# A change to a kernel

A Trainium2 kernel in raw Bass for eight cores. Each change is traced through the code before it is run; then its result is given, and at the end why.

## The inputs

The reference program's inputs, by name, type and shape, before any split over the cores:

~~~text
x: float32 [8, 512, 256]
ctx_1024: float32 [8, 1024, 256]
mask_BxSxS2_if1: int32 [8, 512, 1024]
L0_xattn_w_q: float32 [256, 256]
L0_xattn_b_q: float32 [256]
L0_xattn_w_k: float32 [256, 256]
L0_xattn_b_k: float32 [256]
L0_xattn_w_v: float32 [256, 256]
L0_xattn_b_v: float32 [256]
L0_xattn_w_o: float32 [256, 256]
L0_xattn_b_o: float32 [256]
L0_ffn_w_gate: float32 [704, 256]
L0_ffn_w_up: float32 [704, 256]
L0_ffn_w_down: float32 [256, 704]
~~~

## The kernel

This version passes the check below. Parts that the changes do not touch are left out, as marked.

~~~python
import numpy as np
def build(nc, io):
    from concourse import mybir
    from contextlib import ExitStack
    f32, bf16, i32 = mybir.dt.float32, mybir.dt.bfloat16, mybir.dt.int32
    ALU, ACT, AX = mybir.AluOpType, mybir.ActivationFunctionType, mybir.AxisListType
# ... lines 7 to 13 stand in the diff
    HM = P // DK
    MT = H // HM
# ... lines 16 to 21 stand in the diff
    SETS = G * KT
    RING = 6
    NPROB = 3
    BLK = 16
    I = io["w_gate_up"].shape[1] // DC // 2
    IK = io["w_down"].shape[1] // D
    IP = IK * P
    FINE = ((0, 256), (256, 256), (512, I - 512))
    WIDE = ((0, I // 2), (I // 2, I // 2))
# ... lines 31 to 35 left out
    UNIT = 1.5 * 2.0 ** 22
    QSTEPS = 9
    UNTIE = 1.0 - 2.0 ** -22
    WPIECE = 704
    NWP = DC * 2 * I // WPIECE
# ... lines 41 to 48 stand in the diff
    TAIL = [(("gu", 1, 0), (4, 5)), (("op", 2), (AHEAD[2],)), (("op", 3), (AHEAD[3],)), (("gu", 1, 1), (0, 1)),
            (("th", 0, 0), (7,)), (("th", 0, 1), (6,)), (("th", 0, 2), (7,)), (("dn", 0), (6,)), (("tq", 2), (2,)), (("tq", 3), (3,)),
# ... lines 51 to 60 stand in the diff
    ABS = [st[1:] for st in BY_ACT if st[0] == "abs"]
    FIRST = [st for t in sorted(EARLY) for st in EARLY[t]]
    REDO = [st for t in range(TT) for st in [("op", t), ("tq", t)] + [("gu", t, ch) for ch in range(len(FINE))] + [("th", t, 0), ("th", t, 1), ("dn", t)]]
    F_STEPS = [(0,) + st for st in FIRST] + [(0,) + st for st, _ in TAIL] + [(1,) + st for st in REDO]
    FI = {st: k for k, st in enumerate(F_STEPS)}
# ... lines 66 to 81 left out
    with ExitStack() as ctx:
        def sb(name, shape, dt=f32):
            return ctx.enter_context(nc.sbuf_tensor(name, shape, dt))
        def pb(name, shape, dt=f32):
            return ctx.enter_context(nc.psum_tensor(name, shape, dt))
        def sem(name):
            return ctx.enter_context(nc.semaphore(name))
        ident, ones8, ones = sb("ident", [P, P]), sb("ones8", [HM, P]), sb("ones", [P, 1])
        neghalf, warm = sb("neghalf", [P, 1]), sb("warm", [P, 512], bf16)
# ... lines 91 to 105 stand in the diff
        pk, pq = sb("pk", [HM, MT, 2]), sb("pq", [HM, HALVES, MT])
        bound, diag = sb("bound", [HM, HALVES, MT]), sb("diag", [HM, HALVES, MT, HM])
        bsh = sb("bsh", [P, HALVES, MT, 2])
        v_aug = sb("v_aug", [P, KT, H, DK + 1])
# ... lines 110 to 116 stand in the diff
        g_v = mask_in[:, 0:2, :].rearrange("p t s -> p (t s)").bitcast(f32).rearrange("p (k e) -> p k e", k=KT)
        x2, xq = sb("x2", [P, TT, D]), sb("xq", [P, TT, D])
        y = xn
        hid, qm, xm = sb("hid", [P, TT, IP]), sb("qm", [P, 2, DPIECE]), sb("xm", [P, TH, D])
# ... lines 121 to 126 stand in the diff
        wsc, wrs = (sb(n, [P, (DC * 2 * I + IK * D) // BLK]) for n in ("wsc", "wrs"))
        score = pb("score", [P, RING, 512])
        o_ps, bankM = pb("o_ps", [P, 512]), pb("bankM", [P, 512])
        def f_bank_of(k, n=0):
# ... lines 131 to 138 stand in the diff
        id0, id_ready, head_cut, head_ready, neg_ready, vones_ready, ones_ready, warm_ready, fac_ready, pad_ready = (
            sem(n) for n in ("id0", "id_ready", "head_cut", "head_ready", "neg_ready", "vones_ready",
                             "ones_ready", "warm_ready", "fac_ready", "pad_ready"))
        mv_ready, eps_added, rstd_ready, xn_ready = (sem(n) for n in ("mv_ready", "eps_added", "rstd_ready", "xn_ready"))
        xt_filled, xt_kept = sem("xt_filled"), sem("xt_kept")
        k_filled, k_kept, k_squared = sem("k_filled"), sem("k_kept"), sem("k_squared")
        q_filled, q_squared, q1_squared, qz_ready = (sem(n) for n in ("q_filled", "q_squared", "q1_squared", "qz_ready"))
        k1_filled, k1_kept, k1_squared, xt1_kept = sem("k1_filled"), sem("k1_kept"), sem("k1_squared"), sem("xt1_kept")
        n_filled, n_taken, diag_ready, b_filled, b_ready = (sem(n) for n in ("n_filled", "n_taken", "diag_ready", "b_filled", "b_ready"))
# ... lines 148 to 159 stand in the diff
        y_added, y_stored, y_again, dve_chain, passed = sem("y_added"), sem("y_stored"), sem("y_again"), sem("dve_chain"), sem("passed")
        block = ctx.enter_context(nc.Block())
        def f_freed(eng, k):
            gu = F_STEPS[k][1] == "gu"
            eng.wait_ge(f_taken if gu else f_copied, sum((st[1] == "gu") == gu for st in F_STEPS[:k + 1]))
        def piece(k):
            if k < NWP:
                n, lo, raw, dst = WPIECE, k * WPIECE, wgu_raw, wguT[:].rearrange("p c n -> p (c n)")
# ... lines 168 to 176 left out
        def v_bank(kt):
            whole = o_ps[:] if kt < 2 else score[:, 5, :] if kt < 4 else bankM[:]
            return whole[:, D * (kt % 2):D * (kt % 2 + 1)]
# ... lines 180 to 186 left out
            return eng.value_load(flag_word[0:1, 0:1], min_val=0, max_val=1)
        @block.sync
# ... lines 189 to 198 stand in the diff
                load(wgu_raw[:, cols], io["w_gate_up"][:, cols], wgu_loaded[u])
            load(xres[:, 2:4, :], io["x"][:, 2:4, :], x_loaded[1])
# ... lines 201 to 226 left out
        def _(pool):
# ... lines 228 to 242 left out
            def inv_std(var, out, added, ready, n):
                nc.gpsimd.tensor_scalar(out, var, EPS, None, ALU.add).then_inc(added, 1)
                pool.wait_ge(added, n + 1)
                nc.gpsimd.tensor_tensor(out, out, neghalf[:].to_broadcast([P, out.shape[1]]), ALU.pow).then_inc(ready, 1)
            def scale_weight(k):
                b, nb, raw, _ = piece(k)
                pool.wait_ge(w_rounded, k + 1)
                nc.gpsimd.tensor_tensor(blocks_of(raw), blocks_of(raw), each(wsc[:, b:b + nb]), ALU.mult).then_inc(w_scaled, 1)
# ... lines 251 to 266 stand in the diff
            scale_weight(1)
            pool.wait_ge(xn_ready, TT)
            pool.wait_ge(bo_loaded, 16)
            for t in range(TT):
                nc.gpsimd.tensor_tensor(xres[:, t, :], xres[:, t, :], bo[:], ALU.add).then_inc(xres_ready, 1)
# ... lines 272 to 305 left out
            add_residual(2)
        @block.scalar
# ... lines 308 to 320 stand in the diff
                wide = len(F_BANKS[k]) == 2
                if wide:
                    act.wait_ge(gate_filled, WIDES.index(st) + 1)
# ... lines 324 to 331 stand in the diff
                elif kind == "tq":
                    nc.scalar.copy(xqT[:, t], bank[:, 0:D].rearrange("p (c s) -> p c s", c=DC)).then_inc(f_copied, 1)
                elif kind == "gu":
                    o, n = pieces(st[0], t)[st[3]]
                    if wide:
                        ins = nc.scalar.activation(hid[:, t, o:o + n], bank[:, 0:n], ACT.Silu)
                    else:
                        ins = nc.scalar.activation(hid[:, t, o:o + n], bank[:, 0:n], ACT.Tanh, scale=0.5)
                    ins.then_inc(f_tanh, 1)
# ... lines 341 to 367 stand in the diff
                hf, m = divmod(g, MT)
                act.wait_ge(qk_done, t + 1)
# ... lines 370 to 373 left out
                u = 2 * (s % (RING // 2))
                nc.scalar.activation(prob[:, t % NPROB, 2 * p:2 * p + 2, :], score[:, u:u + 2, :], ACT.Exp, scale=SCALE,
# ... lines 376 to 387 stand in the diff
            with act.If(flag > 0):
                for r in range(H * TT):
                    alone(act, g_shifted, r + 1)
                    nc.scalar.activation(g_prob, g_prob, ACT.Exp, bias=g_max[:, 1:2], scale=SCALE,
                                         accum_out=g_den[:, 0:1]).then_inc(g_exp, 1)
# ... lines 393 to 398 left out
        def _(dve):
            count = [0]
            rounded_to = [0] * (NWP + 2)
            def link(ins):
                count[0] += 1
                ins.then_inc(dve_chain, 1)
                dve.wait_ge(dve_chain, count[0])
            def round_stage(k, v, sc, rs, m, pre):
                if k == 0:
                    return nc.vector.tensor_reduce(sc, blocks_of(v), AX.X, ALU.max, apply_absolute_value=True)
                if k == 1:
                    return nc.vector.tensor_scalar(sc, sc, pre[0], 1e-12, ALU.mult, ALU.max)
                if k == 2:
                    return nc.vector.reciprocal(rs, sc)
                if k == 3:
                    return nc.vector.scalar_tensor_tensor(blocks_of(v), blocks_of(v), pre[1], each(rs), ALU.mult, ALU.mult)
                if k == 4:
                    return nc.vector.tensor_scalar(m.bitcast(i32), v.bitcast(i32), 0x7F800000, None, ALU.bitwise_and)
                if k == 5:
                    return nc.vector.tensor_scalar(m, m, 1.0, MAGIC, ALU.max, ALU.mult)
                if k == 6:
                    return nc.vector.tensor_tensor(v, v, m, ALU.add)
                if k == 7:
                    return nc.vector.tensor_tensor(v, v, m, ALU.subtract)
                return nc.vector.tensor_tensor(blocks_of(v), blocks_of(v), each(sc), ALU.mult)
# ... lines 424 to 458 left out
            def moments(u):
                dve.wait_ge(x_loaded[u], 16)
                for t in (2 * u, 2 * u + 1):
                    ins = nc.vector.bn_stats(stat[:, t, :], xres[:, t, :])
                link(ins)
                for t in (2 * u, 2 * u + 1):
                    ins = nc.vector.bn_aggr(mv[:, t, :], stat[:, t, :])
                ins.then_inc(mv_ready, 1)
            def scaled(u):
                dve.wait_ge(mv_ready, u + 1)
                dve.wait_ge(rstd_ready, u + 1)
                for t in (2 * u, 2 * u + 1):
                    nc.vector.tensor_scalar(xn[:, t, :], xres[:, t, :], mv[:, t, 0:1], rstd[:, t:t + 1],
                                            ALU.subtract, ALU.mult).then_inc(xn_ready, 1)
# ... lines 473 to 485 stand in the diff
                nc.vector.scalar_tensor_tensor(qz[:, m, hf], src, bq[:, m:m + 1], pm[:].unsqueeze(2).to_broadcast([P, PAR, SH]),
                                               ALU.add, ALU.mult).then_inc(qz_ready, 1)
            def square_q1(m):
                dve.wait_ge(qz_ready, 2 + m + 1)
                link(nc.vector.tensor_tensor(qsq[:, 1, m, :], qz[:, m, 1, 0, :], qz[:, m, 1, 1, :], ALU.add))
                nc.vector.tensor_tensor(qsq[:, 1, m, :], qsq[:, 1, m, :], qsq[:, 1, m, :], ALU.mult).then_inc(q1_squared, 1)
            def peak_k(n, m, half, bank):
                dve.wait_ge(n_filled, n)
                nc.vector.tensor_reduce(pk[:, m, half:half + 1], bank[0:HM, :], AX.X, ALU.max).then_inc(n_taken, 1)
            def peak_q(n, hf, bank):
                dve.wait_ge(n_filled, n)
                nc.vector.tensor_reduce(pq[:, hf, :], bank[0:HM, :].rearrange("p (m q) -> p m q", m=MT), AX.X, ALU.max).then_inc(n_taken, 1)
# ... lines 498 to 506 left out
            def shifts(n, hf, ms, bank):
                dve.wait_ge(b_filled, n)
                src = bank[:, 0:HM * len(ms)].rearrange("p (e h) -> p e h", h=4)
                nc.vector.tensor_reduce(bsh[:, hf, ms[0]:ms[-1] + 1, :].rearrange("p m e -> p (m e)"), src, AX.X, ALU.min).then_inc(b_ready, 1)
            def keep_v(kt):
                if kt == 0:
                    dve.wait_ge(bv_loaded, 16)
                    dve.wait_ge(vones_ready, 1)
                dve.wait_ge(v_filled, (2, 2, 4, 4)[kt] if kt < 4 else kt + 1)
                bank = v_bank(kt)
# ... lines 517 to 527 stand in the diff
            def flag_out():
                dve.wait_ge(fl_filled, 1)
                link(nc.vector.tensor_scalar(flag_word[:, 0:1], bankM[0:1, 0:1], 0.5, None, ALU.is_gt))
                nc.vector.tensor_copy(flag_word[:, 1:2], flag_word[:, 0:1]).then_inc(flag_ready, 1)
            def o_step(g):
                hf, m = divmod(g, MT)
# ... lines 534 to 538 left out
                link(nc.vector.tensor_tensor(oc[:].rearrange("p (c a d) -> p a c d", a=PAR, d=DK),
                                             oT[:].rearrange("p (a c r) -> p a c r", a=PAR, r=32)[:, :, :, 0:DK],
                                             oden[:].rearrange("p (a c) -> p a c", a=PAR).unsqueeze(3).to_broadcast([P, PAR, SH // 32, DK]),
                                             ALU.mult))
# ... lines 543 to 569 stand in the diff
                                             apply_absolute_value=True))
                dve.wait_ge(rscale_ready, u + 1)
# ... lines 572 to 592 left out
            def hidden(t, ch, again=0):
# ... lines 594 to 601 left out
                else:
                    link(nc.vector.scalar_tensor_tensor(hg, hg, 1.0, bank[:, 0:n], ALU.add, ALU.mult))
                    nc.vector.scalar_tensor_tensor(hg, hg, 0.5, bank[:, n:2 * n], ALU.mult, ALU.mult).then_inc(f_taken, 1)
            def hidden_again(t):
                b0 = D // BLK
                tiles = []
                for ch, (lo, n) in enumerate(FINE):
                    f_freed(dve, FI[(1, "gu", t, ch)])
                    hi = lo + n
# ... lines 611 to 643 stand in the diff
                done = [0]
# ... lines 645 to 698 left out
            nc.vector.memset(ones8[:], 1.0).then_inc(ones_ready, 1)
# ... lines 700 to 727 stand in the diff
            weight((0, 1), 3, 4)
# ... lines 729 to 768 left out
            o_step(2)
# ... lines 770 to 806 stand in the diff
        @block.tensor
# ... lines 808 to 816 stand in the diff
                    for t in range(TH):
                        pe.wait_ge(xn_ready, TH * hf + t + 1)
                        ins = nc.tensor.transpose(bank[:, SH * c + P * t:SH * c + P * (t + 1)], xn[:, TH * hf + t, c * P:(c + 1) * P], ident[:])
                ins.then_inc(xt_filled, 1)
# ... lines 821 to 831 stand in the diff
            def bounds(n, hf, ms, bank):
                pe.wait_ge(diag_ready, n)
                mm(bank[:, 0:HM * len(ms)], ones8[:], diag[:, hf, ms[0]:ms[-1] + 1, :].rearrange("p m h -> p (m h)")).then_inc(b_filled, 1)
            def qk(t):
# ... lines 836 to 853 stand in the diff
                             qz[rows, m, hf].rearrange("p a q -> p (a q)"))
                ins.then_inc(qk_done, 1)
            def pv(t):
                g, kt = divmod(t, KT)
                hf, m = divmod(g, MT)
# ... lines 859 to 868 left out
            def f_step(st):
# ... lines 870 to 879 left out
                        pe.wait_ge(o_free, G)
# ... lines 881 to 894 stand in the diff
                        ins = nc.tensor.transpose(bank[:, j * P:(j + 1) * P], xq[:, t, j * P:(j + 1) * P], ident[:])
# ... lines 896 to 971 left out
            def side(t, slot):
# ... lines 973 to 989 stand in the diff
                        pe.wait_ge(flagcol_ready, 1)
# ... lines 991 to 997 stand in the diff
                    bounds(2, 0, (1,), bankM)
# ... lines 999 to 1016 left out
                        f_step((0,) + st)
# ... lines 1018 to 1049 stand in the diff
                    qk(t)
                    side(t, 0)
# ... lines 1052 to 1068 left out
def chunked(w):
    k, n = w.shape
    return np.ascontiguousarray(w.reshape(k // 128, 128, n).transpose(1, 0, 2))
def laid_out(i):
# ... lines 1073 to 1076 left out
    shared = {"w_gate_up": blocks(gate_up), "w_down": blocks(filled)}
    for n in "vo":
# ... lines 1079 to 1085 stand in the diff
    for c in range(i["x"].shape[0]):
# ... lines 1087 to 1093 stand in the diff
    import concourse.bacc as bacc
    from concourse import mybir
# ... lines 1096 to 1098 left out
    io = {name: nc.dram_tensor(name, a.shape, mybir.dt.from_np(a.dtype), kind="ExternalInput").ap()
# ... lines 1100 to 1104 left out
~~~

## The check

Each version is built for the chip and then run in the instruction-level simulator with its race detector on. The run must end, and the outputs must be finite and agree with the reference within bounds. A version can fail by a data race, a semaphore race, a deadlock, NaN or inf, wrong values, a read of memory that it has not written, or a refusal by the build. The simulator fills memory that was never written with NaN and refuses most reads of bytes that still belong to an earlier tile.

## Change 1, to the kernel above

~~~diff
--- before.py
+++ after.py
@@ -7,7 +7,7 @@
     P = 128
     TT, D = io["x"].shape[1:]
     S = TT * P
-    S2 = io["ctx"].shape[3] * 2
+    S2 = io["ctx"].shape[3] * io["ctx"].shape[1]
     H, DK = 16, 16
     KT = S2 // P
     DC = D // P
@@ -16,6 +16,7 @@
     PAR = 2
     GH = P // 32
     HALVES = 2
+    QUARTERS = 4
     TH = TT // HALVES
     SH = S // HALVES
     G = HALVES * MT
@@ -41,8 +42,9 @@
     DPIECE = IK * D // 2
     WARM = 16
     BANKM = 7
-    EARLY = {17: [("op", 0)], 18: [("op", 1)], 21: [("tq", 0)], 22: [("tq", 1)], 25: [("gu", 0, 0)], 27: [("gu", 0, 1)], 29: [("gu", 0, 2)]}
+    EARLY = {17: [("op", 0)], 18: [("op", 1)], 22: [("tq", 0)], 23: [("tq", 1)], 25: [("gu", 0, 0)], 27: [("gu", 0, 1)], 29: [("gu", 0, 2)]}
     FLAG_AT = 24
+    LOOKS = {8: 0, 10: 1, 17: 2, 18: 3}
     AHEAD = {2: 2, 3: 3}
     def pieces(again, t):
         return FINE if again or t == 0 else WIDE
@@ -51,10 +53,10 @@
             (("gu", 2, 0), (4, 5)), (("gu", 2, 1), (0, 1)), (("gu", 3, 0), (2, 3)), (("th", 1, 0), (7,)), (("th", 1, 1), (6,)),
             (("dn", 1), (4,)), (("gu", 3, 1), (6, 7)), (("th", 2, 0), (5,)), (("th", 2, 1), (0,)), (("dn", 2), (1,)),
             (("th", 3, 0), (2,)), (("th", 3, 1), (3,)), (("dn", 3), (4,))]
-    BY_ACT = [("abs", 0, 2), ("gu", 1, 0), ("op", 2), ("op", 3), ("gu", 1, 1), ("th", 0, 0), ("th", 0, 1), ("th", 0, 2),
-              ("absx", 2), ("absx", 3), ("dn", 0), ("tq", 2), ("tq", 3), ("abs", 1, 0), ("abs", 1, 1), ("gu", 2, 0), ("gu", 2, 1), ("abs", 2, 0),
-              ("gu", 3, 0), ("th", 1, 0), ("th", 1, 1), ("abs", 2, 1), ("dn", 1), ("gu", 3, 1), ("abs", 3, 0), ("th", 2, 0), ("th", 2, 1),
-              ("abs", 3, 1), ("dn", 2), ("th", 3, 0), ("th", 3, 1), ("dn", 3)]
+    BY_ACT = [("gu", 1, 0), ("less", 2), ("op", 2), ("less", 3), ("op", 3), ("gu", 1, 1), ("th", 0, 0), ("th", 0, 1), ("th", 0, 2),
+              ("absx", 2), ("absx", 3), ("dn", 0), ("tq", 2), ("tq", 3), ("abs", 1, 0, 2), ("gu", 2, 0), ("gu", 2, 1),
+              ("gu", 3, 0), ("th", 1, 0), ("th", 1, 1), ("abs", 2, 0, 2), ("abs", 3, 0, 1), ("dn", 1), ("gu", 3, 1), ("th", 2, 0), ("th", 2, 1),
+              ("abs", 3, 1, 2), ("dn", 2), ("th", 3, 0), ("th", 3, 1), ("dn", 3)]
     BY_POOL = [(0, 0), (0, 1), (0, 2), (1, 0), (1, 1), (2, 0), (2, 1), (3, 0)]
     BY_DVE = [(3, 1)]
     ADDED = [0, 1, 2]
@@ -91,15 +93,14 @@
         primed = sb("primed", [P, 1])
         headsum, pm = sb("headsum", [P, HM], bf16), sb("pm", [P, PAR])
         bv, bo = sb("bv", [P, D]), sb("bo", [P, D])
-        wk_in, wq_in = sb("wk_in", [P, DC * D + MT]), sb("wq_in", [P, DC * D + MT])
-        wkT, wqT = (w[:, 0:DC * D].rearrange("p (c n) -> p c n", c=DC) for w in (wk_in, wq_in))
-        bk, bq = wk_in[:, DC * D:DC * D + MT], wq_in[:, DC * D:DC * D + MT]
+        wk_in, wq_in = sb("wk_in", [P, MT, DC * P + 1]), sb("wq_in", [P, MT, DC * P + 1])
+        bk, bq = wk_in[:, :, DC * P], wq_in[:, :, DC * P]
         wvT, woT = sb("wvT", [P, DC, D]), sb("woT", [P, DC, D])
         wgu_raw, wguT = sb("wgu_raw", [P, DC * 2 * I]), sb("wguT", [P, DC, 2 * I])
         wd_raw, wdT = sb("wd_raw", [P, IK * D]), sb("wdT", [P, IK, D])
         xres, xn = sb("xres", [P, TT, D]), sb("xn", [P, TT, D])
         stat, mv, rstd = sb("stat", [P, TT, 6]), sb("mv", [P, TT, 2]), sb("rstd", [P, TT])
-        xT, cT = sb("xT", [P, HALVES, DC, SH]), sb("cT", [P, 2, DC, 512])
+        xT, cT = sb("xT", [P, HALVES, DC, SH]), sb("cT", [P, QUARTERS, DC, S2 // QUARTERS])
         kT = sb("kT", [P, MT, S2])
         qz = sb("qz", [P, MT, HALVES, PAR, SH])
         ksq, qsq = sb("ksq", [P, MT, S2], bf16), sb("qsq", [P, HALVES, MT, SH], bf16)
@@ -110,7 +111,7 @@
         prob = sb("prob", [P, NPROB, GH, 512])
         oT, oden, oc = sb("oT", [P, 512]), sb("oden", [P, 16]), sb("oc", [P, SH])
         on = sb("on", [P, MT, S])
-        mask_in, lows = sb("mask_in", [P, TT, S2], i32), sb("lows", [P, S2], i32)
+        mask_in, zeros = sb("mask_in", [P, TT, S2], i32), sb("zeros", [P, TT])
         flags, flagcol, flag_word = sb("flags", [P, 4]), sb("flagcol", [P, 1]), sb("flag_word", [1, 2], i32)
         g_mask, g_keep, g_prob, g_probT = (prob[:, k // 2, 2 * (k % 2):2 * (k % 2) + 2, :].rearrange("p a s -> p (a s)") for k in range(4))
         g_max, g_den = sb("g_max", [P, 2]), sb("g_den", [P, 2])
@@ -121,6 +122,7 @@
         fm, fx = sb("fm", [P, 2, IP], bf16), sb("fx", [P, TH, D], bf16)
         hqT, xqT = sb("hqT", [P, TT, IK, P]), sb("xqT", [P, TT, DC, P])
         stat2, mv2 = sb("stat2", [P, TT, 6]), sb("mv2", [P, TT, 2])
+        negmean = sb("negmean", [P, TT])
         rstd2, rscale, rfac = sb("rstd2", [P, TT]), sb("rscale", [P, TT, 2]), sb("rfac", [P, 2])
         g_var, g_std, g_tmp = sb("g_var", [P, 1]), sb("g_std", [P, 1]), sb("g_tmp", [P, 1])
         qsc, qrs = sb("qsc", [P, TT, (D + I) // BLK]), sb("qrs", [P, TT, (D + I) // BLK])
@@ -131,8 +133,9 @@
             u = F_BANKS[k][n]
             return score[:, u, :] if u < RING else (o_ps, bankM)[u - RING][:]
         x_loaded = [sem(f"x_loaded{u}") for u in range(HALVES)]
-        ctx_loaded = [sem(f"ctx_loaded{u}") for u in range(2)]
-        wk_loaded, wq_loaded, wv_loaded, wo_loaded, wd_loaded = (sem(f"w_{n}_loaded") for n in ("k", "q", "v", "o", "d"))
+        ctx_loaded = [sem(f"ctx_loaded{u}") for u in range(3)]
+        wk_loaded = [sem(f"w_k_loaded{m}") for m in range(MT)]
+        wq_loaded, wv_loaded, wo_loaded, wd_loaded = (sem(f"w_{n}_loaded") for n in ("q", "v", "o", "d"))
         bv_loaded, bo_loaded = (sem(f"b_{n}_loaded") for n in ("v", "o"))
         wgu_loaded = [sem(f"w_gu_loaded{u}") for u in range(2)]
         mask_loaded = [sem(f"mask_loaded{u}") for u in range(2)]
@@ -148,12 +151,12 @@
         v_filled, v_taken = sem("v_filled"), sem("v_taken")
         qk_done, exp_done, pv_done, o_free, o_norm = (sem(n) for n in ("qk_done", "exp_done", "pv_done", "o_free", "o_norm"))
         wgu_ready, wd_ready, w_rounded, w_scaled = (sem(n) for n in ("wgu_ready", "wd_ready", "w_rounded", "w_scaled"))
-        mask_seen, lows_ready, flagcol_ready, fl_filled, flag_ready = (sem(n) for n in ("mask_seen", "lows_ready", "flagcol_ready", "fl_filled", "flag_ready"))
+        mask_seen, flagcol_ready, fl_filled, flag_ready = (sem(n) for n in ("mask_seen", "flagcol_ready", "fl_filled", "flag_ready"))
         g_loaded, g_score, g_free, g_shifted, g_exp, g_scaled, g_turned, g_copied, g_out, g_kept, dve_g, g_root, g_rooted = (
             sem("g_" + n) for n in ("loaded", "score", "free", "shifted", "exp", "scaled", "turned", "copied", "out", "kept", "dve",
                                     "root", "rooted"))
-        f_filled, gate_filled, f_copied, f_taken, f_tanh, xres_ready, mv2_ready, xc_taken = (
-            sem(n) for n in ("f_filled", "gate_filled", "f_copied", "f_taken", "f_tanh", "xres_ready", "mv2_ready", "xc_taken"))
+        f_filled, gate_filled, f_copied, f_taken, f_tanh, xres_ready, mv2_ready, neg_made, xc_ready = (
+            sem(n) for n in ("f_filled", "gate_filled", "f_copied", "f_taken", "f_tanh", "xres_ready", "mv2_ready", "neg_made", "xc_ready"))
         eps2_added, rstd2_ready, rscale_ready, xq_ready, hq_ready = (
             sem(n) for n in ("eps2_added", "rstd2_ready", "rscale_ready", "xq_ready", "hq_ready"))
         h_scaled, h_abs, h_rounded, hq_made, x_scaled, x_abs = (sem(n) for n in ("h_scaled", "h_abs", "h_rounded", "hq_made", "x_scaled", "x_abs"))
@@ -189,10 +192,8 @@
         def _(sp):
             def load(dst, src, s):
                 sp.dma_start(dst, src).then_inc(s, 16)
-            load(cT[:, 0], io["ctx"][:, 0], ctx_loaded[0])
-            load(wvT[:], io["w_v"], wv_loaded)
-            sp.wait_ge(ctx_loaded[0], 16)
-            load(cT[:, 1], io["ctx"][:, 1], ctx_loaded[1])
+            for u, (lo, hi) in enumerate(((0, 1), (1, 2), (2, QUARTERS))):
+                load(cT[:, lo:hi], io["ctx"][:, lo:hi], ctx_loaded[u])
             load(bv[:], io["b_v"].partition_broadcast(P), bv_loaded)
             for u in range(2):
                 cols = slice(DC * I * u, DC * I * (u + 1))
@@ -251,16 +252,6 @@
             pool.wait_ge(neg_ready, 1)
             pool.wait_ge(mv_ready, 1)
             inv_std(mv[:, 0:2, 1], rstd[:, 0:2], eps_added, rstd_ready, 0)
-            for u in range(2):
-                pool.wait_ge(mask_loaded[u], 16)
-                nc.gpsimd.tensor_tensor(mask_in[:, 2 * u, :], mask_in[:, 2 * u, :], mask_in[:, 2 * u + 1, :], ALU.mult).then_inc(mask_seen, 1)
-            pool.wait_ge(mask_seen, 2)
-            nc.gpsimd.tensor_tensor(lows[:], mask_in[:, 0, :], mask_in[:, 2, :], ALU.mult).then_inc(mask_seen, 1)
-            n = S2
-            while n > 256:
-                n //= 2
-                pool.wait_ge(mask_seen, 3 + (S2 // (2 * n)).bit_length() - 1)
-                nc.gpsimd.tensor_tensor(lows[:, 0:n], lows[:, 0:n], lows[:, n:2 * n], ALU.mult).then_inc(mask_seen if n > 256 else lows_ready, 1)
             pool.wait_ge(mv_ready, 2)
             inv_std(mv[:, 2:4, 1], rstd[:, 2:4], eps_added, rstd_ready, 1)
             scale_weight(0)
@@ -308,13 +299,23 @@
         def _(act):
             def load(dst, src, s):
                 act.dma_start(dst, src).then_inc(s, 16)
-            load(wk_in[:], io["w_k"], wk_loaded)
+            for m in range(MT):
+                load(wk_in[:, m], io["w_k"][:, m], wk_loaded[m])
+            load(wvT[:], io["w_v"], wv_loaded)
             load(xres[:, 0:2, :], io["x"][:, 0:2, :], x_loaded[0])
             load(wq_in[:], io["w_q"], wq_loaded)
             act.wait_ge(ones_ready, 1)
             nc.scalar.activation(primed[:], ones[:], ACT.Exp)
-            def square_k(lo, src):
-                nc.scalar.activation(ksq[:, 0, lo:lo + src.shape[1]], src, ACT.Square, bias=bk[:, 0:1]).then_inc(k_squared, 1)
+            def square_k(m, lo, n, ready):
+                nc.scalar.activation(ksq[:, m, lo:lo + n], kT[:, m, lo:lo + n], ACT.Square).then_inc(ready, 1)
+            def look(t):
+                act.wait_ge(mask_loaded[t // 2], 16)
+                nc.scalar.activation(mask_in[:, t, :].bitcast(f32), mask_in[:, t, :], ACT.Relu, scale=-1.0, bias=1.0,
+                                     accum_out=zeros[:, t:t + 1]).then_inc(mask_seen, 1)
+            def less_mean(t):
+                act.wait_ge(neg_made, t - TH + 1)
+                bank = f_bank_of(FI[(0, "op", t)])
+                nc.scalar.activation(xq[:, t, :], bank[:, 0:D], ACT.Identity, bias=negmean[:, t:t + 1]).then_inc(xc_ready, 1)
             def evac(st):
                 k, kind, t = FI[st], st[1], st[2]
                 bank = f_bank_of(k)
@@ -324,8 +325,8 @@
                 else:
                     act.wait_ge(f_filled, k + 1)
                 if kind == "op":
-                    if st[0] == 0 and t >= TH:
-                        act.wait_ge(xc_taken, t - TH + 1)
+                    if st[0] == 0:
+                        act.wait_ge(neg_made, t - TH + 1)
                     nc.scalar.copy(x2[:, t, :], bank[:, 0:D]).then_inc(f_copied, 1)
                 elif kind == "dn":
                     nc.scalar.copy(y[:, t, :], bank[:, 0:D]).then_inc(f_copied, 1)
@@ -341,27 +342,28 @@
                 else:
                     js = blocks_in(st)
                     nc.scalar.copy(hqT[:, t, js[0]:js[-1] + 1, :].rearrange("p k t -> p (k t)"), bank[:, 0:P * len(js)]).then_inc(f_copied, 1)
-            def magnitude(t, ch):
-                act.wait_ge(h_scaled, ABS.index((t, ch)) + 1)
-                lo, n = pieces(0, t)[ch]
-                nc.scalar.activation(fm[:, t % 2, lo:lo + n], hid[:, t, lo:lo + n], ACT.Abs, scale=2.0 ** 22).then_inc(h_abs, 1)
+            def magnitude(t, first, end):
+                act.wait_ge(h_scaled, ABS.index((t, first, end)) + 1)
+                lo, hi = WIDE[first][0], sum(WIDE[end - 1])
+                nc.scalar.activation(fm[:, t % 2, lo:hi], hid[:, t, lo:hi], ACT.Abs, scale=2.0 ** 22).then_inc(h_abs, 1)
             def magnitude_x(t):
                 act.wait_ge(x_scaled, t - TH + 1)
                 nc.scalar.activation(fx[:, t - TH, :], xq[:, t, :], ACT.Abs, scale=2.0 ** 22).then_inc(x_abs, 1)
-            act.wait_ge(k_kept, 1)
-            square_k(0, score[:, 0, :])
-            act.wait_ge(k1_kept, 1)
-            nc.scalar.activation(ksq[:, 1, 0:512], score[:, 1, :], ACT.Square, bias=bk[:, 1:2]).then_inc(k1_squared, 1)
+            for u in range(2):
+                act.wait_ge(k_kept, u + 1)
+                square_k(0, 256 * u, 256, k_squared)
+                act.wait_ge(k1_kept, u + 1)
+                square_k(1, 256 * u, 256, k1_squared)
             act.wait_ge(xt_filled, 1)
-            nc.scalar.copy(xT[:, 0].rearrange("p c s -> p (c s)"), score[:, 2, :]).then_inc(xt_kept, 1)
+            nc.scalar.copy(xT[:, 0].rearrange("p c s -> p (c s)"), bankM[:]).then_inc(xt_kept, 1)
+            act.wait_ge(k_filled, 4)
+            nc.scalar.activation(ksq[:, 0, 768:S2], score[:, 2, 0:256], ACT.Square, bias=bk[:, 0:1]).then_inc(k_squared, 1)
+            act.wait_ge(k_kept, 3)
+            square_k(0, 512, 256, k_squared)
             act.wait_ge(q_filled, 1)
-            nc.scalar.activation(qsq[:, 0, 1, :], score[:, 5, 0:SH], ACT.Square, bias=bq[:, 1:2]).then_inc(q_squared, 1)
+            nc.scalar.activation(qsq[:, 0, 1, :], score[:, 1, 0:SH], ACT.Square, bias=bq[:, 1:2]).then_inc(q_squared, 1)
             act.wait_ge(qz_ready, 1)
             nc.scalar.activation(qsq[:, 0, 0, :], score[:, 4, 0:SH], ACT.Square, bias=bq[:, 0:1]).then_inc(q_squared, 1)
-            act.wait_ge(k_filled, 3)
-            square_k(768, score[:, 2, 0:256])
-            act.wait_ge(k_kept, 2)
-            square_k(512, score[:, 3, 0:256])
             for s in range(2 * SETS):
                 t, p = divmod(s, 2)
                 g, kt = divmod(t, KT)
@@ -376,12 +378,17 @@
                                      bias=bsh[:, hf, m, p:p + 1]).then_inc(exp_done, 1)
                 if p == 1:
                     for st in EARLY.get(t, []):
-                        evac((0,) + st)
+                        if st[0] != "op":
+                            evac((0,) + st)
+                    if t in LOOKS:
+                        look(LOOKS[t])
             for st in BY_ACT:
                 if st[0] == "abs":
                     magnitude(*st[1:])
                 elif st[0] == "absx":
                     magnitude_x(st[1])
+                elif st[0] == "less":
+                    less_mean(st[1])
                 else:
                     evac((0,) + st)
             flag = flag_of(act)
@@ -473,13 +480,13 @@
             def keep_k(n, lo, src):
                 dve.wait_ge(k_filled, n)
                 nc.vector.tensor_scalar(kT[:, 0, lo:lo + src.shape[1]], src, bk[:, 0:1], None, ALU.add).then_inc(k_kept, 1)
-            def keep_k1(half, bank):
-                dve.wait_ge(k1_filled, half + 1)
-                nc.vector.tensor_scalar(kT[:, 1, 512 * half:512 * (half + 1)], bank, bk[:, 1:2], None, ALU.add).then_inc(k1_kept, 1)
-            def square_k1(half):
-                dve.wait_ge(k1_kept, half + 1)
-                src = kT[:, 1, 512 * half:512 * (half + 1)]
-                nc.vector.tensor_tensor(ksq[:, 1, 512 * half:512 * (half + 1)], src, src, ALU.mult).then_inc(k1_squared, 1)
+            def keep_k1(n, lo, src):
+                dve.wait_ge(k1_filled, n)
+                nc.vector.tensor_scalar(kT[:, 1, lo:lo + src.shape[1]], src, bk[:, 1:2], None, ALU.add).then_inc(k1_kept, 1)
+            def square_k1():
+                dve.wait_ge(k1_kept, 3)
+                src = kT[:, 1, 512:S2]
+                nc.vector.tensor_tensor(ksq[:, 1, 512:S2], src, src, ALU.mult).then_inc(k1_squared, 1)
             def masked(hf, m, bank):
                 dve.wait_ge(q_filled, hf + 1)
                 src = bank.unsqueeze(1).to_broadcast([P, PAR, SH])
@@ -517,11 +524,11 @@
                 nc.vector.tensor_tensor(v_aug[:, kt, :, 0:DK], bank.rearrange("p (h e) -> p h e", e=DK),
                                         bv[:].rearrange("p (h e) -> p h e", e=DK), ALU.add).then_inc(v_taken, 1)
             def flag_inputs():
-                dve.wait_ge(lows_ready, 1)
-                link(nc.vector.tensor_reduce(flags[:, 0:1], lows[:, 0:256], AX.X, ALU.min))
+                dve.wait_ge(mask_seen, TT)
+                link(nc.vector.tensor_reduce(flags[:, 0:1], zeros[:], AX.X, ALU.max))
                 dve.wait_ge(b_ready, 3)
                 link(nc.vector.tensor_reduce(flags[:, 1:2], bsh[:].rearrange("p f m e -> p (f m e)"), AX.X, ALU.min))
-                link(nc.vector.tensor_scalar(flags[:, 2:3], flags[:, 0:1], 0.5, None, ALU.is_ge))
+                link(nc.vector.tensor_scalar(flags[:, 2:3], flags[:, 0:1], 0.0, None, ALU.is_le))
                 link(nc.vector.tensor_scalar(flags[:, 3:4], flags[:, 1:2], -ROOM, None, ALU.is_ge))
                 link(nc.vector.tensor_tensor(flagcol[:], flags[:, 2:3], flags[:, 3:4], ALU.mult))
                 nc.vector.tensor_scalar(flagcol[:], flagcol[:], -1.0, 1.0, ALU.mult, ALU.add).then_inc(flagcol_ready, 1)
@@ -543,27 +550,32 @@
                 nc.vector.transpose(on[:, m, SH * hf:SH * (hf + 1)], oc[:]).then_inc(o_norm, 1)
             def project(t, again=0):
                 k = FI[(again, "op", t)]
-                late = t >= TH and not again
-                if late:
+                if again:
+                    f_freed(dve, k)
+                else:
+                    dve.wait_ge(xres_ready, t + 1)
                     dve.wait_ge(f_filled, k + 1)
-                else:
+                    nc.vector.tensor_tensor(x2[:, t, :], f_bank_of(k)[:, 0:D], xres[:, t, :], ALU.add).then_inc(f_copied, 1)
                     f_freed(dve, k)
-                src = f_bank_of(k)[:, 0:D] if late else x2[:, t, :]
-                link(nc.vector.bn_stats(stat2[:, t, :], src))
+                link(nc.vector.bn_stats(stat2[:, t, :], x2[:, t, :]))
                 nc.vector.bn_aggr(mv2[:, t, :], stat2[:, t, :]).then_inc(mv2_ready, 1)
                 dve.wait_ge(mv2_ready, t + 1 + again * TT)
-                ins = nc.vector.tensor_scalar(xq[:, t, :], src, mv2[:, t, 0:1], None, ALU.subtract)
-                if late:
-                    ins.then_inc(xc_taken, 1)
-                    dve.wait_ge(xc_taken, t - TH + 1)
-                else:
-                    link(ins)
+                link(nc.vector.tensor_scalar(xq[:, t, :], x2[:, t, :], mv2[:, t, 0:1], None, ALU.subtract))
+            def project_late(t):
+                k = FI[(0, "op", t)]
+                dve.wait_ge(f_filled, k + 1)
+                link(nc.vector.bn_stats(stat2[:, t, :], f_bank_of(k)[:, 0:D]))
+                nc.vector.bn_aggr(mv2[:, t, :], stat2[:, t, :]).then_inc(mv2_ready, 1)
+                dve.wait_ge(mv2_ready, t + 1)
+                nc.vector.tensor_scalar(negmean[:, t:t + 1], mv2[:, t, 0:1], -1.0, None, ALU.mult).then_inc(neg_made, 1)
             def inputs_again(t):
                 nb = D // BLK
                 rounded([(xq[:, t, :], qsc[:, t, 0:nb], qrs[:, t, 0:nb], xm[:, t % 2, :], (rscale[:, t, 0:1], rscale[:, t, 1:2]))], xq_ready)
             def inputs(u, by_act):
                 nb = D // BLK
                 ts = range(TH * u, TH * u + TH)
+                if by_act:
+                    dve.wait_ge(xc_ready, TH)
                 v, m = (w.rearrange("p t d -> p (t d)") for w in (xq[:, TH * u:TH * u + TH, :], xm[:]))
                 sc, rs = qsc[:, TH * u:TH * u + TH, 0:nb], qrs[:, TH * u:TH * u + TH, 0:nb]
                 link(nc.vector.tensor_reduce(sc, xq[:, TH * u:TH * u + TH, :].rearrange("p t (b e) -> p t b e", e=BLK), AX.X, ALU.max,
@@ -611,33 +623,36 @@
                     bs = slice(b0 + lo // BLK, b0 + hi // BLK)
                     tiles.append((hid[:, t, lo:hi], qsc[:, t, bs], qrs[:, t, bs], qm[:, t % 2, lo:hi], (1.0 / 6.0, UNTIE)))
                 rounded(tiles, hq_ready)
-            def of_chunk(t, ch):
-                lo, n = pieces(0, t)[ch]
-                bs = slice((D + lo) // BLK, (D + lo + n) // BLK)
-                return hid[:, t, lo:lo + n], qsc[:, t, bs], qrs[:, t, bs], fm[:, t % 2, lo:lo + n]
-            def front(t, ch):
-                v, sc, rs, m = of_chunk(t, ch)
-                f_freed(dve, FI[(0, "gu", t, ch)])
+            def of_chunks(t, first, end):
+                lo = pieces(0, t)[first][0]
+                hi = sum(pieces(0, t)[end - 1])
+                bs = slice((D + lo) // BLK, (D + hi) // BLK)
+                return hid[:, t, lo:hi], qsc[:, t, bs], qrs[:, t, bs], fm[:, t % 2, lo:hi]
+            def front(t, first, end):
+                v, sc, rs, m = of_chunks(t, first, end)
+                f_freed(dve, FI[(0, "gu", t, end - 1)])
                 for k in range(3):
                     link(round_stage(k, v, sc, rs, m, (1.0 / 6.0, UNTIE)))
                 ins = round_stage(3, v, sc, rs, m, (1.0 / 6.0, UNTIE))
-                if (t, ch) in ABS:
+                if (t, first, end) in ABS:
                     ins.then_inc(h_scaled, 1)
                 else:
                     link(ins)
-            def back(t, ch):
-                v, sc, rs, m = of_chunk(t, ch)
-                if (t, ch) in ABS:
-                    dve.wait_ge(h_abs, ABS.index((t, ch)) + 1)
+            def back(t, first, end):
+                v, sc, rs, m = of_chunks(t, first, end)
+                if (t, first, end) in ABS:
+                    dve.wait_ge(h_abs, ABS.index((t, first, end)) + 1)
                     link(nc.vector.scalar_tensor_tensor(v, m, UNIT, v, ALU.max, ALU.subtract))
-                    ins = nc.vector.scalar_tensor_tensor(v, m, UNIT, v, ALU.max, ALU.subtract)
+                    for ch in range(first, end):
+                        v, sc, rs, m = of_chunks(t, ch, ch + 1)
+                        ins = nc.vector.scalar_tensor_tensor(v, m, UNIT, v, ALU.max, ALU.subtract)
+                        if (t, ch) in BY_POOL:
+                            ins.then_inc(h_rounded, 1)
                 else:
                     for k in range(4, 7):
                         link(round_stage(k, v, sc, rs, xm[:, 0, 0:v.shape[1]], None))
-                    ins = round_stage(7, v, sc, rs, xm[:, 0, 0:v.shape[1]], None)
-                if (t, ch) in BY_POOL:
-                    ins.then_inc(h_rounded, 1)
-                else:
+                    ins = round_stage(7, v, sc, rs, xm[:, 0, 0:v.shape[1]], None).then_inc(h_rounded, 1)
+                if (t, end - 1) in BY_DVE:
                     link(ins)
                     round_stage(8, v, sc, rs, m, None).then_inc(hq_ready, 1)
             def general():
@@ -700,28 +715,30 @@
             dve.sem_inc(g_kept, 1)
             dve.wait_ge(head_ready, 1)
             link(nc.vector.tensor_reduce(pm[:], headsum[:].rearrange("p (a b) -> p b a", b=PAR), AX.X, ALU.add))
-            moments(0)
-            keep_k(1, 0, score[:, 0, :])
-            scaled(0)
-            keep_k1(0, score[:, 1, :])
-            peak_k(1, 0, 0, bankM)
+            keep_k(1, 0, score[:, 0, 0:256])
+            keep_k1(1, 0, score[:, 1, 0:256])
             keep_v(0)
             keep_v(1)
+            keep_k(2, 256, score[:, 2, 0:256])
+            keep_k1(2, 256, score[:, 3, 0:256])
+            moments(0)
+            keep_v(2)
+            keep_v(3)
+            scaled(0)
+            peak_k(1, 0, 0, score[:, 4, :])
+            keep_k(3, 512, score[:, 0, 0:256])
+            dve.wait_ge(k_squared, 3)
+            keep_k(4, 768, score[:, 2, 0:256])
             masked(0, 0, score[:, 4, 0:SH])
             dve.wait_ge(q_squared, 1)
-            masked(0, 1, score[:, 5, 0:SH])
-            keep_k(2, 512, score[:, 3, 0:256])
-            dve.wait_ge(k_squared, 2)
-            keep_k(3, 768, score[:, 2, 0:256])
-            peak_q(2, 0, o_ps)
-            keep_v(2)
-            keep_v(3)
-            peak_k(3, 0, 1, score[:, 4, :])
+            masked(0, 1, score[:, 1, 0:SH])
+            peak_k(2, 0, 1, score[:, 5, :])
+            peak_q(3, 0, o_ps)
             spread(0, (0,), 3)
             shifts(1, 0, (0,), o_ps)
             weight((0,), 0, 1)
-            keep_k1(1, bankM[:])
-            square_k1(1)
+            keep_k1(3, 512, bankM[:])
+            square_k1()
             weight((1,), 0, 1)
             weight((0, 1), 1, 3)
             keep_v(4)
@@ -770,37 +787,33 @@
             flag_out()
             weight((4, 5), 6, 8)
             hidden(0, 0)
-            front(0, 0)
-            back(0, 0)
+            front(0, 0, 1)
+            back(0, 0, 1)
             weight((4, 5), 8, 9)
             hidden(0, 1)
-            front(0, 1)
-            back(0, 1)
+            front(0, 1, 2)
+            back(0, 1, 2)
             hidden(0, 2)
-            front(0, 2)
+            front(0, 2, 3)
+            back(0, 2, 3)
             o_step(3)
-            back(0, 2)
+            project_late(2)
+            project_late(3)
             hidden(1, 0)
-            project(2)
-            project(3)
+            inputs(1, True)
             hidden(1, 1)
-            inputs(1, True)
-            front(1, 0)
-            front(1, 1)
-            back(1, 0)
-            back(1, 1)
+            front(1, 0, 2)
             hidden(2, 0)
-            front(2, 0)
+            back(1, 0, 2)
             hidden(2, 1)
-            front(2, 1)
-            back(2, 0)
+            front(2, 0, 2)
             hidden(3, 0)
-            front(3, 0)
-            back(2, 1)
+            front(3, 0, 1)
+            back(2, 0, 2)
             hidden(3, 1)
-            back(3, 0)
-            front(3, 1)
-            back(3, 1)
+            back(3, 0, 1)
+            front(3, 1, 2)
+            back(3, 1, 2)
             flag = flag_of(dve)
             with dve.If(flag > 0):
                 general()
@@ -808,9 +821,9 @@
         def _(pe):
             def mm(out, lhsT, rhs, start=True, stop=True):
                 return nc.tensor.matmul(out, lhsT, rhs, start=start, stop=stop)
-            def project_k(bank, m, half, lo=0):
+            def project_k(bank, m, quarter):
                 for c in range(DC):
-                    ins = mm(bank, wkT[:, c, m * P:(m + 1) * P], cT[:, half, c, lo:lo + bank.shape[1]], c == 0, c == DC - 1)
+                    ins = mm(bank, wk_in[:, m, c * P:(c + 1) * P], cT[:, quarter, c, :], c == 0, c == DC - 1)
                 return ins
             def turn_x(bank, hf):
                 for c in range(DC):
@@ -821,11 +834,11 @@
             def project_q(banks, hf):
                 for m in range(MT):
                     for c in range(DC):
-                        ins = mm(banks[m], wqT[:, c, m * P:(m + 1) * P], xT[:, hf, c, :], c == 0, c == DC - 1)
+                        ins = mm(banks[m], wq_in[:, m, c * P:(c + 1) * P], xT[:, hf, c, :], c == 0, c == DC - 1)
                 ins.then_inc(q_filled, 1)
             def project_v(kt):
                 for c in range(DC):
-                    ins = mm(v_bank(kt), cT[:, kt // 4, c, kt % 4 * P:(kt % 4 + 1) * P], wvT[:, c, :], c == 0, c == DC - 1)
+                    ins = mm(v_bank(kt), cT[:, kt // 2, c, kt % 2 * P:(kt % 2 + 1) * P], wvT[:, c, :], c == 0, c == DC - 1)
                 ins.then_inc(v_filled, 1)
             def norms(bank, squares):
                 mm(bank[0:HM, :], headsum[:], squares).then_inc(n_filled, 1)
@@ -836,18 +849,20 @@
                 g, kt = divmod(t, KT)
                 hf, m = divmod(g, MT)
                 if t == 0:
-                    pe.wait_ge(k_kept, 3)
+                    pe.wait_ge(k_kept, 4)
                     pe.wait_ge(k_squared, 3)
-                    pe.wait_ge(k1_squared, 1)
+                    pe.wait_ge(k1_kept, 2)
+                    pe.wait_ge(qz_ready, 2)
+                    pe.wait_ge(q_squared, 1)
                 else:
                     pe.wait_ge(exp_done, 2 * t - 1)
                 if t == 1:
-                    pe.wait_ge(n_taken, 3)
-                    pe.wait_ge(v_taken, 4)
+                    pe.wait_ge(q_squared, 2)
+                    pe.wait_ge(n_taken, 2)
                 if kt == 0:
                     pe.wait_ge(qz_ready, g + 1)
                     if g == 1:
-                        pe.wait_ge(k1_kept, 2)
+                        pe.wait_ge(k1_kept, 3)
                 for j in range(GH):
                     rows = slice(32 * j, 32 * j + 32)
                     ins = mm(score[:, (GH * t + j) % RING, :], kT[rows, m, kt * P:(kt + 1) * P],
@@ -881,14 +896,13 @@
                 if k == FI[(0, "gu", 0, 0)]:
                     pe.wait_ge(flag_ready, 1)
                 if kind == "op":
-                    ahead = not again and t in AHEAD
-                    if not ahead:
-                        pe.wait_ge(xres_ready, t + 1)
+                    ahead, summed = not again and t in AHEAD, not again and t < TH
+                    if again:
                         mm(bank[:, 0:D], ident[:], xres[:, t, :], True, False)
-                        pe.wait_ge(wo_loaded, 16)
+                    pe.wait_ge(wo_loaded, 16)
                     pe.wait_ge(o_norm, G + 1 if again else MT * (t // TH + 1))
                     for j in range(DC - 1 if ahead else 0, DC):
-                        ins = mm(bank[:, 0:D], on[:, j, t * P:(t + 1) * P], woT[:, j, :], False, j == DC - 1)
+                        ins = mm(bank[:, 0:D], on[:, j, t * P:(t + 1) * P], woT[:, j, :], summed and j == 0, j == DC - 1)
                 elif kind == "tq":
                     pe.wait_ge(xq_ready, t + 1 + again * TT)
                     for j in range(DC):
@@ -973,17 +987,17 @@
                 if slot == 0:
                     if t == 0:
                         bounds(1, 0, (0,), o_ps)
-                        pe.wait_ge(n_taken, 1)
-                        project_k(bankM[:], 1, 1).then_inc(k1_filled, 1)
+                        project_k(bankM[:, 0:256], 1, 2)
+                        project_k(bankM[:, 256:512], 1, 3).then_inc(k1_filled, 1)
                     elif t == 1:
-                        pe.wait_ge(k1_kept, 2)
+                        pe.wait_ge(k1_kept, 3)
                         project_v(4)
                     elif t in (2, 3, 4):
                         pe.wait_ge(v_taken, t + 3)
                         project_v(t + 3)
                     elif t == 5:
                         pe.wait_ge(v_taken, KT)
-                        pe.wait_ge(k1_squared, 1)
+                        pe.wait_ge(k1_squared, 2)
                         norms(bankM, ksq[:, 1, 0:512])
                     elif t == FLAG_AT:
                         f_freed(pe, FI[(0, "tq", 1)])
@@ -991,7 +1005,7 @@
                         mm(bankM[0:1, 0:1], flagcol[:], ones[:]).then_inc(fl_filled, 1)
                 elif t == 5:
                     pe.wait_ge(n_taken, 4)
-                    pe.wait_ge(k1_squared, 2)
+                    pe.wait_ge(k1_squared, 3)
                     norms(bankM, ksq[:, 1, 512:S2])
                 elif t == 6:
                     pe.wait_ge(n_taken, 5)
@@ -1018,32 +1032,38 @@
             pe.wait_ge(warm_ready, 1)
             for _ in range(WARM):
                 mm(bankM[:], warm[:, 0:P], warm[:])
-            pe.wait_ge(wk_loaded, 16)
             pe.wait_ge(ctx_loaded[0], 16)
-            project_k(score[:, 0, :], 0, 0).then_inc(k_filled, 1)
-            project_k(score[:, 1, :], 1, 0).then_inc(k1_filled, 1)
-            pe.wait_ge(head_ready, 1)
-            pe.wait_ge(k_squared, 1)
-            norms(bankM, ksq[:, 0, 0:512])
-            pe.wait_ge(id_ready, 1)
-            turn_x(score[:, 2, :], 0)
+            pe.wait_ge(wk_loaded[0], 16)
+            project_k(score[:, 0, 0:256], 0, 0).then_inc(k_filled, 1)
+            pe.wait_ge(wk_loaded[1], 16)
+            project_k(score[:, 1, 0:256], 1, 0).then_inc(k1_filled, 1)
             pe.wait_ge(wv_loaded, 16)
             project_v(0)
             project_v(1)
+            pe.wait_ge(ctx_loaded[1], 16)
+            project_k(score[:, 2, 0:256], 0, 1).then_inc(k_filled, 1)
+            project_k(score[:, 3, 0:256], 1, 1).then_inc(k1_filled, 1)
+            project_v(2)
+            project_v(3)
+            pe.wait_ge(head_ready, 1)
+            pe.wait_ge(k_squared, 2)
+            norms(score[:, 4, :], ksq[:, 0, 0:512])
+            pe.wait_ge(id_ready, 1)
+            turn_x(bankM, 0)
+            pe.wait_ge(ctx_loaded[2], 16)
+            pe.wait_ge(k_kept, 2)
+            project_k(score[:, 0, 0:256], 0, 2).then_inc(k_filled, 1)
+            project_k(score[:, 2, 0:256], 0, 3).then_inc(k_filled, 1)
             pe.wait_ge(wq_loaded, 16)
             pe.wait_ge(xt_kept, 1)
-            project_q((score[:, 4, 0:SH], score[:, 5, 0:SH]), 0)
-            pe.wait_ge(ctx_loaded[1], 16)
-            project_k(score[:, 3, 0:256], 0, 1, 0).then_inc(k_filled, 1)
-            project_k(score[:, 2, 0:256], 0, 1, 256).then_inc(k_filled, 1)
-            pe.wait_ge(v_taken, 2)
+            pe.wait_ge(n_taken, 1)
+            pe.wait_ge(k1_kept, 1)
+            project_q((score[:, 4, 0:SH], score[:, 1, 0:SH]), 0)
+            pe.wait_ge(v_taken, 4)
+            pe.wait_ge(k_squared, 4)
+            norms(score[:, 5, :], ksq[:, 0, 512:S2])
             pe.wait_ge(q_squared, MT)
             norms(o_ps, qsq[:, 0].rearrange("p m q -> p (m q)"))
-            pe.wait_ge(qz_ready, 2)
-            project_v(2)
-            project_v(3)
-            pe.wait_ge(k_squared, 3)
-            norms(score[:, 4, :], ksq[:, 0, 512:S2])
             pe.wait_ge(ones_ready, 2)
             for t in range(SETS + 1):
                 if t < SETS:
@@ -1079,7 +1099,9 @@
         shared[f"w_{n}"] = chunked(np.asarray(i[f"L0_xattn_w_{n}"]).T)
     for n in "qk":
         w, b = np.asarray(i[f"L0_xattn_w_{n}"]), np.asarray(i[f"L0_xattn_b_{n}"])
-        shared[f"w_{n}"] = np.ascontiguousarray(np.concatenate([chunked(w.T).reshape(128, -1), b.reshape(-1, 128).T], axis=1))
+        turned = chunked(w.T).reshape(128, w.shape[1] // 128, -1, 128).transpose(0, 2, 1, 3)
+        turned = turned.reshape(128, turned.shape[1], -1)
+        shared[f"w_{n}"] = np.ascontiguousarray(np.concatenate([turned, b.reshape(-1, 128).T[:, :, None]], axis=2))
     for n in "vo":
         shared[f"b_{n}"] = np.ascontiguousarray(i[f"L0_xattn_b_{n}"])
     per_core = []
@@ -1087,7 +1109,7 @@
         ctx = chunked(np.asarray(i["ctx_1024"][c]).T)
         per_core.append(dict(
             shared, x=chunked(np.asarray(i["x"][c])),
-            ctx=np.ascontiguousarray(ctx.reshape(128, ctx.shape[1], 2, -1).transpose(0, 2, 1, 3)),
+            ctx=np.ascontiguousarray(ctx.reshape(128, ctx.shape[1], 4, -1).transpose(0, 2, 1, 3)),
             mask=chunked(np.asarray(i["mask_BxSxS2_if1"][c]))))
     return per_core
 def kernel(**inputs):
~~~

### Trace

1. The hunks, in order.
 - S2 now comes from `shape[3]*shape[1]`; `QUARTERS`, `LOOKS` are new; `tq` early slots move to 22, 23.
 - `BY_ACT`: `abs` entries carry a chunk range; `less` entries are new.
 - Buffers: `wk_in`, `wq_in` `[P, MT, 257]`; `cT` in quarters; `lows` becomes `zeros`; `negmean` is new.
 - Semaphores: `wk_loaded` per m, three `ctx_loaded`, `neg_made`, `xc_ready`; `lows_ready`, `xc_taken` go.
 - Loads are split and `wvT` moves to the ACT queue; the Pool mask products go.
 - ACT: new K squares, `look`, `less_mean`, ranged `magnitude`.
 - DVE: `keep_k1`, `square_k1`, `flag_inputs`, `project`, `project_late`, `front`/`back` and the main order.
 - PE: quartered K, opening order, `qk` waits, `op`; the host packs weights and context to match.

2. Layout. DC=MT=2, P=128, SH=256, S2=1024. The host makes `turned` `[128, MT, DC*128]` and appends `b...[:, :, None]`, giving 257 columns. `wk_in[:, m, c*P:(c+1)*P]` is then the old (c, m) block, and column 256 is the bias. Context becomes `[128, 4, DC, 256]`, so S2 is 256*4. `cT[:, kt // 2, c, kt % 2 * P...]` gives quarter 0 for kt=0, 1 and quarter 3 for kt=7. Shapes agree.

3. Opening, K. PE fills score 0 (`k_filled` 1), score 1 (`k1_filled` 1), o_ps (v 0, 1), score 2 (`k_filled` 2), score 3 (`k1_filled` 2), score 5 (v 2, 3). DVE takes them in that order. ACT squares from `kT` after `k_kept` 1, `k1_kept` 1, then 2 and 2, so it does not meet DVE in these banks. `norms(score[:, 4, :])` waits `k_squared` 2. Can quarters 2 and 3 overwrite scores 0 and 2 too soon? `pe.wait_ge(k_kept, 2)` covers both DVE reads.

4. Score 2 is read by both ACT and DVE, and the Trainium skill's PSUM page makes even read against read in one bank and quadrant a collision. ACT waits `k_filled` 4, reads, and raises `k_squared` to 3; DVE runs `dve.wait_ge(k_squared, 3)` before `keep_k(4, 768, ...)`. ACT then waits `k_kept` 3 and raises `k_squared` to 4. Neither side waits on the other's later step.

5. X and Q. `turn_x(bankM, 0)` follows the warm matmuls on PE; ACT copies it and raises `xt_kept`. `project_q` writes scores 4 and 1 after `n_taken` 1 and `k1_kept` 1. DVE masks score 4, ACT squares score 1 (`q_squared` 1); then ACT squares score 4 after `qz_ready` 1 and DVE masks score 1 after `q_squared` 1. The banks are swapped only through those waits.

6. Norm counts: score 4 is 1, score 5 is 2, o_ps is 3, matching `peak_k(1)`, `peak_k(2)`, `peak_q(3)` and `spread(0, (0,), 3)`. Score 5 needs v 2, 3 taken, and o_ps needs v 0, 1 taken: `v_taken` 4 precedes both. Later counts still start at 4.

7. `qk(0)` writes scores 0 to 3. `k_kept` 4, `k_squared` 3, `k1_kept` 2, `qz_ready` 2 and `q_squared` 1 cover all their readers. `qk(1)` writes 4, 5, 0, 1: `q_squared` 2, `n_taken` 2 and `exp_done` 1. The slot-0 `project_k` pair into bankM lost `n_taken` 1; the bank's last reader is now the xT copy, already waited by `xt_kept`. The second quarter's start clears bits, not the first quarter's data.

8. `k1_squared` is raised by ACT twice and by DVE once. Could DVE's come before ACT's second? `square_k1` follows `peak_q(3)`, whose norm waited `q_squared` 2, which ACT raises after its second K1 square. Values 2 and 3 are unambiguous.

9. Mask. `look` writes Relu(1 - mask) in place, same 4-byte positions, with a per-partition sum into `zeros`. A sum of 0 means all ones, so max followed by `is_le` 0.0 keeps the old meaning for a 0/1 mask. All four columns are written before `mask_seen` reaches 4. The int32 input is legal for a ScalarE SBUF read; how the builder places the immediate 1.0 is not printed. The place of `flag_inputs()` in DVE's order lies in lines left out; ACT reaches look 3 at t=18 provided that call follows `o_step(1)`, so no cycle is shown.

10. Early op. PE starts with `summed and j == 0`, and DVE adds `xres` after `xres_ready` and `f_filled`: one PSUM input, x2 complete. DVE now raises `f_copied` to 1 and 2; ACT raises 3 at tq 0. Can ACT arrive first? tq 0 needs `xq_ready`, made by DVE from these projections. ACT skips `op` in its early loop, so nothing is counted twice. tq 1 moves to 23 and FLAG at 24 still waits `f_freed` on it.

11. Late op. `project_late` reads bank 2 or 3, links, then raises `neg_made`; ACT's `less_mean` and copy follow that. For t=3 DVE reads bank 3 while ACT reads bank 2. `inputs(1, True)` waits `xc_ready` 2, so xq tiles 2 and 3 are complete. ACT before that needs only gu(1,0) filled and `neg_made`, which DVE has already passed. The `again` path keeps its identity matmul for the residual.

12. Rounding. ABS is (1,0,2), (2,0,2), (3,0,1), (3,1,2); DVE's fronts run in that order, so `h_scaled` and `h_abs` indices match. `back` raises `h_rounded` as 3 for t=0, then 2, 2, 1, in `BY_POOL` order; (3,1) takes the DVE finish. `fm[:, 1]` is reused at t=3: `front(3, 0, 1)` follows `back(1, 0, 2)` on strict-FIFO VectorE, so ACT's overwrite comes after the reads.

13. Tail cycle check. `back(1, 0, 2)` needs ACT's abs right after tq 3, ahead of gu(2,0). `hidden(3, 0)` needs gu(3,0), which ACT runs before th(1,*). `back(2, 0, 2)` needs abs after th(1,1), fed by `back(1, 0, 2)`. `hidden(3, 1)` needs dn(1), whose bank 4 was freed by `hidden(2, 0)`. `back(3, 1, 2)` follows th(2,*), fed by `back(2, 0, 2)`. Every needed step lies earlier.

14. No fault follows from the printed lines. The riskiest access is the double read of score 2, closed by `dve.wait_ge(k_squared, 3)`. What remains open is the unseen position of `flag_inputs()` and the Relu operands. The forecast is a pass.

Verdict before the run: it passes the check (chance of passing: 77 in 100).

### Result

The version passed the check. It also gave the right result on a Trainium2 chip.

## Why change 1 passed

A near version failed with a data race:

~~~text
RaceCondition: Single-core race (core 0)
READ(xres) without proper synchronization with prior op WRITE(xres) which is Pool instruction #22, but this READ is only synchronized with Pool instructions through #21.
Prior Instruction I-145 :  PL TensorTensor wait:S[b_o_loaded]>=16 out=[dt.float32@xres_set:[[1024, 128], [1, 256]]] in=[dt.float32@xres_set:[[1024, 128], [1, 256]], dt.float32@bo_set:[[256, 128], [1, 256]]] op=AluOpType.add  update:S[xres_ready]++1
[cut]
~~~

From that version to this one:

~~~diff
--- before.py
+++ after.py
@@ -554,4 +554,5 @@
                     f_freed(dve, k)
                 else:
+                    dve.wait_ge(xres_ready, t + 1)
                     dve.wait_ge(f_filled, k + 1)
                     nc.vector.tensor_tensor(x2[:, t, :], f_bank_of(k)[:, 0:D], xres[:, t, :], ALU.add).then_inc(f_copied, 1)
~~~

The change moves the residual sum for tiles 0 and 1 from the PE to the DVE. Before it, `mm(bank[:, 0:D], ident[:], xres[:, t, :], True, False)` sat behind `pe.wait_ge(xres_ready, t + 1)`. So the wait for the Pool's in-place `xres[:, t, :] + bo` was on the PE, and DVE, which for these tiles read ACT's copy of the bank in `x2`, got it through the PE and ACT. After the change the PE's `op` step takes that matmul only `if again:`, and no longer waits for `xres_ready` there. DVE reads `xres` itself in `nc.vector.tensor_tensor(x2[:, t, :], f_bank_of(k)[:, 0:D], xres[:, t, :], ALU.add)`. For these two tiles `f_filled` now says that the attention projection is in PSUM; it says nothing of the Pool's add into `xres`.

The line that holds is `dve.wait_ge(xres_ready, t + 1)`. Pool raises `xres_ready` once per tile in tile order, so count t + 1 covers tile t.

The near version lacks exactly that line. Its message names the write as Pool I-145, an add of `bo` that updates `xres_ready`, and a READ(xres) synchronised only through Pool #21 where #22 is the write. The reading instruction is cut, but the one line that differs is a DVE wait directly ahead of DVE's add in `project`, and with it the race is gone, so the read that lacked the wait is that add. The rule comes from the message and the code: a reader on another engine must be synchronized with the writer's engine through the write itself, here by the wait on `xres_ready`.

The trace in hindsight. The forecast was right. Step 10 decided it: DVE adds `xres` "after `xres_ready` and `f_filled`". It did not say that the PE's wait had gone with the moved matmul, which is why the DVE line is essential. Step 14 instead called score 2 the riskiest access; that pair is ordered by `dve.wait_ge(k_squared, 3)`, but the near version broke elsewhere.

Steps 9 and 14 left the place of `flag_inputs()` and the Relu operands open, resting on left-out lines and builder behaviour; the pass settles both for this check, and the chip run gave the right result.

To carry over. When an operand's read moves from one engine to another, check that the wait on its writer moves too: here a full PSUM bank no longer implied that Pool had finished `xres`.
